# A change to a kernel

A Trainium2 kernel in raw Bass. Each change is traced through the code before it is run; then its result is given, and at the end why.

## The inputs

The reference program's inputs, by name, type and shape:

~~~text
x: float32 [6250, 128]
src: int32 [100000]
dst: int32 [100000]
edge_attr_128: float32 [100000, 128]
edge_attr_16: float32 [100000, 16]
edge_weight: float32 [100000]
L0_gnn_Wm1: float32 [306, 128]
L0_gnn_bm1: float32 [128]
L0_gnn_Wm2: float32 [128, 128]
L0_gnn_bm2: float32 [128]
L0_gnn_Wm3: float32 [128, 128]
L0_gnn_bm3: float32 [128]
L0_gnn_Wu1: float32 [256, 128]
L0_gnn_bu1: float32 [128]
L0_gnn_Wu2: float32 [128, 128]
L0_gnn_bu2: float32 [128]
L0_gnn_Wi1: float32 [128, 128]
L0_gnn_bi1: float32 [128]
L0_gnn_Wi2: float32 [128, 128]
L0_gnn_bi2: float32 [128]
L1_gnn_att_w: float32 [1, 384]
L1_gnn_att_b: float32 [1]
~~~

## The kernel

This version passes the check below. Parts that the changes do not touch are left out, as marked.

~~~python
import math
N, E, H = 6250, 100000, 128
P = 128
NB = 49
NP = NB * P
ME = 512
M = 196
LASTB = E - ME
DUP = M * ME - E
TR = 6400
K = 4
RAD = 50
GRP = 4
W = 78
TOP = NP - W
FULL = NB - 1
NE, NGP, NOD = 8, 6, 4
NRD, NVAL, NQW = 6, 3, 4
NWN, NO2, NPR = 4, 4, 2
NCT, NCO, NCP = 7, 6, 3
RC = H + 3
GROUPS = ((62, 6, 504, 408), (51, 5, 404, 324), (39, 4, 296, 232), (27, 3, 188, 148), (17, 2, 104, 80))
NG = len(GROUPS)
FIRST = [sum(q[0] for q in GROUPS[:i]) for i in range(NG)]
LAST = [sum(q[0] for q in GROUPS[:i + 1]) - 1 for i in range(NG)]
# ... lines 26 to 31 stand in the diff
    return next(i for i in range(NG) if m <= LAST[i])
def make_units():
    out = []
    for g, (_, k, _, _) in enumerate(GROUPS):
        nb = min(3, 6 // k)
        out += [(g, b, min(nb, NB - b), 0, k) for b in range(0, NB, nb)]
    return out
def make_nodes():
    done = [min(M, math.ceil(math.sqrt(2 * P * (j + 1) / N) * E / ME) + 2) for j in range(NPAIR - 2)] + [M, M]
# ... lines 41 to 45 left out
NDONE, NTICK = make_nodes()
# ... lines 47 to 58 left out
NQ, NM = P - W, N // (P - W)
NLK = 5
assert NQ * NM == N and NM <= P - 3
def limits():
    low = [2 * P * sum(1 for k in NDONE[:-2] if k <= m) for m in range(M)]
    high = [FREE - W if m < NFREE else 2 * EARLY * P - W if m < NEARLY else TOP for m in range(M)]
# ... lines 65 to 69 left out
def make_ticks():
    ticks = {}
    first = 0
    for g in range(NG):
        n = sum(1 for q in UNITS if q[0] == g) + (SKIP if g == 0 else 0)
        if g < NG - 1:
            a = max(LAST[g] + 7, RL + (BATCH[1][1] - BATCH[1][0] + 1) // 2 + 13)
            d = LAST[g + 1] + 7 - a
            for j in range(n):
                ticks.setdefault(a + j * d // n, []).append(first + j)
        else:
            ticks.setdefault(M + 5, []).extend(range(first, first + n + 2))
        first += n
# ... lines 83 to 87 left out
def make_fills():
    out = []
    for g, (_, k, mn, mnl) in enumerate(GROUPS):
        for r in range(mn, k * P, 28):
            out.append((g, 0, FULL, r, min(r + 28, k * P)))
        out.append((g, FULL, NB, mnl, k * P))
# ... lines 94 to 100 stand in the diff
    def __init__(self, e, met=(), base=()):
        self.e, self.met, self.base = e, dict(met), dict(base)
    def wait_ge(self, sem, value):
        if value > 0:
            value += self.base.get(sem.name, 0)
        if self.met.get(sem.name, 0) < value:
            self.e.wait_ge(sem, value)
            self.met[sem.name] = value
class Region:
    def __init__(self, t, size):
        self.t, self.size, self.off = t, size, 0
    def take(self, shape, dt, words):
        assert self.off + words <= self.size
        v = self.t[:, self.off:self.off + words]
        self.off += words
        if dt is not None:
            v = v.bitcast(dt)
        if len(shape) == 2:
            v = v.rearrange("p (a b) -> p a b", a=shape[0])
        if len(shape) == 3:
            v = v.rearrange("p (a b c) -> p a b c", a=shape[0], b=shape[1])
        return v
PRO = ("z0", "zx", "z1", "brow", "cst", "risrc", "ridst", "ld", "c0", "c1", "b3", "r0", "rt", "r1", "r2", "xt", "xtc",
       "r3", "bsr", "relrow", "rd", "rb", "rel", "flag", "c2", "wt", "c3", "wready", "pp", "pv", "qp", "qv", "tp", "tq",
       "acc0", "lim") + tuple(f"pt{i}" for i in range(6))
LAYER = (tuple(f"rb{i}" for i in range(3)) + tuple(f"qw{i}" for i in range(NQW)) + tuple(f"gp{i}" for i in range(NGP))
         + tuple(f"wb{i}" for i in range(4))
         + ("rsq", "rad", "oh", "od", "otd", "cnt", "h1p", "h1", "h2p", "h2", "w", "acch", "zacch", "rks", "rk", "rkm", "rkr",
# ... lines 129 to 138 left out
def gnn_kernel(nc, A, out):
# ... lines 140 to 142 left out
    f32, bf16, i32 = mybir.dt.float32, mybir.dt.bfloat16, mybir.dt.int32
    ALU, ACT, AX = mybir.AluOpType, mybir.ActivationFunctionType, mybir.AxisListType
    V, S, T, G, SP = nc.vector, nc.scalar, nc.tensor, nc.gpsimd, nc.sync
    COEFF = -0.5 / (10.0 / 49.0) ** 2
    ctx = ExitStack()
    with ctx:
# ... lines 149 to 154 left out
        def take(reg, shape, dt=f32):
            n = 1
            for k in shape:
                n *= k
            return reg.take(shape, None if dt == f32 else dt, n // 2 if dt == bf16 else n)
        s = {n: ctx.enter_context(nc.semaphore(n)) for n in PRO + LAYER + NODES + ROWS + REST}
        g = dict(zip(GENERAL, [s[n] for n in REST] + [s[n] for n in PRO if n in USED]))
        banks = [ctx.enter_context(nc.psum_tensor(f"bank{i}", [P, 512], f32)) for i in range(8)]
        rx, rt, ra = region("rx", 6400), region("rt", NP), region("ra", NB * (H + 2) + NP)
# ... lines 164 to 168 left out
        ident, iota = cst[:, 0:128], cst[:, 128:256]
        thr, wcol, dummy, noff, pcol, noffu, pcolk, onec = (cst[:, 256 + i:257 + i] for i in range(8))
# ... lines 171 to 174 left out
        lo = {k: sb("lo_" + k, [P, 4, M]) for k in "sd"}
        hi = {k: sb("hi_" + k, [P, 4, M]) for k in "sd"}
# ... lines 177 to 195 left out
        acc = sb("acc", [P, 3, NB])
# ... lines 197 to 202 left out
        ltb = sb("ltb", [P, P], bf16)
        okv = sb("okv", [P, 3 * NG + 3])
        okr = sb("okr", [1, 1], i32)
        ring = region("ring", 17408)
        zerof = rx.t[:, NB * H:(NB + 1) * H]
        ptab, qtab = dr("ptab", [NP, H]), dr("qtab", [NP, H])
        reld = dr("reld", [2 * P, ME], bf16)
        srcq = dr("srcq", [2 * P, ME], bf16)
        atab, btab = dr("atab", [NP]), dr("btab", [NP])
        bpar = dr("bpar", [NP, 3], bf16)
        gtab = [dr(f"gtab{i}", [NB * CAP[i] + (4 * P if i else RE * ME), RC]) for i in range(NG)]
        tabs = {k: [dr(f"tab_{k}{i}", [TR, H]) for i in range(K)] for k in ("s", "h", "d")}
        rows = take(ra, [2, 2, 512], i32)
        rlo, rhi = take(ra, [2, 512], i32), take(ra, [2, 512], i32)
# ... lines 217 to 220 left out
        ra.off = NB * (H + 2) + FREE
        brow, bres, bpart = take(ra, [3, H])[0:1], take(ra, [2, 3 * H])[0:1], take(ra, [3, 3 * H], bf16)[0:1]
        mn, mx, bs = take(ra, [2]), take(ra, [2]), take(ra, [2])
        bsr = take(ra, [2, P])
        ones1 = take(ra, [1])
        assert ra.off <= NB * (H + 2) + FREE + NGP * 4 * H
        ra.off = NB * (H + 2) + FREE + NGP * 4 * H
        relrow, qrow = [take(ra, [2, ME], bf16) for _ in range(2)]
        stp, stq = [[take(ring, [4, H]) for _ in range(13)] for _ in range(2)]
# ... lines 230 to 235 stand in the diff
        def doubled(t):
            return t[:, 0:DUP // P, M - 1], t[0:DUP % P, DUP // P:DUP // P + 1, M - 1]
        def prologue_sp(e):
            for j, nm in enumerate(("bm2", "bu1", "bi2")):
# ... lines 240 to 242 left out
            for _, name, u in SETS:
                for e0, n, p0, j in ((0, P, 0, 0), (P * ME, 67, 0, 1), (LASTB, 1, 67, 1)):
                    SP.dma_start(rows[p0:p0 + n, u, j, :], A[name][e0:e0 + n * ME].rearrange(
                        "(m e) -> m e", e=ME)).then_inc(s["ri" + name], 16)
# ... lines 247 to 256 left out
            SP.dma_start(attw[:, :, :].rearrange("p a f -> p (a f)"),
                         A["L1_gnn_att_w"].to_broadcast([P, 3 * H])).then_inc(s["ld"], 16)
            SP.dma_start(attb[:, :], A["L1_gnn_att_b"].rearrange("(o f) -> o f", o=1).to_broadcast(
# ... lines 260 to 264 left out
            for k in range(3):
                SP.dma_start(bias3[k:k + 1, :, :].rearrange("o a f -> o (a f)"), bpart[0:1, k, :]).then_inc(s["b3"], 16)
# ... lines 267 to 271 left out
            e.wait_ge(s["relrow"], 2)
            for n, m0 in SPANS:
                SP.dma_start(reld[m0:m0 + n, :], relrow[0:n, m0 // P, :]).then_inc(s["rd"], 16)
# ... lines 275 to 279 left out
            e.wait_ge(s["relrow"], 3)
            for n, m0 in SPANS:
                SP.dma_start(srcq[m0:m0 + n, :], qrow[0:n, m0 // P, :]).then_inc(s["rd"], 16)
# ... lines 283 to 287 left out
        def prologue_act(e):
# ... lines 289 to 296 left out
            for t in range(14):
                q = t
                if q < 13:
                    nq = min(4, NB - 4 * q)
                    e.wait_ge(s["xt"], q + 1)
                    S.copy(xT[:, 4 * q * P:(4 * q + nq) * P], banks[5 + q % 2][:, 0:nq * P]).then_inc(s["xtc"], 1)
# ... lines 303 to 313 left out
        def prologue_dve(e):
# ... lines 315 to 323 left out
            V.tensor_copy(iotab[:, :], iota).then_inc(s["c0"], 1)
# ... lines 325 to 334 left out
            for k, name, u in SETS:
                e.wait_ge(s["ri" + name], RI)
                e.wait_ge(s["r0"], 4 * u)
                V.tensor_single_scalar(rlo, rows[:, u], 127, ALU.bitwise_and).then_inc(s["r0"], 1)
                V.tensor_single_scalar(rhi, rows[:, u], 7, ALU.logical_shift_right).then_inc(s["r0"], 1)
                e.wait_ge(s["r0"], 4 * u + 2)
                e.wait_ge(s["rt"], 4 * u)
                V.tensor_copy(rlf, rlo).then_inc(s["r0"], 1)
                V.tensor_copy(rhf, rhi).then_inc(s["r0"], 1)
                for n, m0 in SPANS:
                    for dstc in (lo[k], hi[k]):
                        e.wait_ge(s["rt"], nt + 1)
                        V.tensor_copy(dstc[:, :, m0:m0 + n], banks[1 + nt % 4][:, :].rearrange(
                            "p (s m) -> p s m", s=4)[:, :, 0:n]).then_inc(s["r1"], 1)
                        nt += 1
            e.wait_ge(s["r1"], 8)
            V.scalar_tensor_tensor(out=mds0, in0=hi["s"][:, :, :], scalar=128.0, in1=lo["s"][:, :, :],
                                   op0=ALU.mult, op1=ALU.add).then_inc(s["r2"], 1)
            V.scalar_tensor_tensor(out=rel[:, :, :], in0=hi["d"][:, :, :], scalar=128.0, in1=lo["d"][:, :, :],
                                   op0=ALU.mult, op1=ALU.add).then_inc(s["r2"], 1)
            e.wait_ge(s["r2"], 1)
            V.tensor_copy(gis[:, :, :], mds0).then_inc(s["r2"], 1)
            e.wait_ge(s["r2"], 3)
            for t in (lo["s"], hi["s"], lo["d"], hi["d"]):
                for v in doubled(t):
                    V.memset(v, -1.0).then_inc(s["r2"], 1)
            V.tensor_scalar(ltb[:, :], iota, pcol, None, ALU.is_gt).then_inc(s["r2"], 1)
            V.tensor_reduce(mn, rows[:, 1], AX.X, ALU.min).then_inc(s["r3"], 1)
            V.tensor_reduce(mx, rows[:, 1], AX.X, ALU.max).then_inc(s["r3"], 1)
            e.wait_ge(s["r3"], 2)
            V.tensor_scalar(bs, mn, float(TOP), None, ALU.min).then_inc(s["r3"], 1)
            e.wait_ge(s["r3"], 3)
            V.tensor_copy(bsr, bs.rearrange("p (a o) -> p a o", o=1).to_broadcast([P, 2, P])).then_inc(s["r3"], 1)
            for j in range(2):
                V.tensor_scalar(relrow[:, j, :], rows[:, 1, j, :], bs[:, j:j + 1], None, ALU.subtract).then_inc(s["relrow"], 1)
            V.tensor_tensor(mx, mx, bs, ALU.subtract).then_inc(s["r3"], 1)
            e.wait_ge(s["r3"], 5)
            V.tensor_scalar(mx, mx, float(W - 1), None, ALU.is_gt).then_inc(s["bsr"], 1)
# ... lines 373 to 378 stand in the diff
            V.tensor_scalar(okv[0:1, 3 * NG:3 * NG + 1], banks[6][0:1, 256:257], 0.0, None, ALU.is_equal)
# ... lines 380 to 388 stand in the diff
            e.wait_ge(s["r0"], 10)
            V.tensor_copy(rlo, rlf).then_inc(s["r0"], 1)
            e.wait_ge(s["r0"], 11)
            V.tensor_single_scalar(rhi, rlo, 20, ALU.logical_shift_right).then_inc(s["r0"], 1)
            e.wait_ge(s["r0"], 12)
            V.tensor_copy(qrow, rhi).then_inc(s["relrow"], 1)
            e.wait_ge(s["b3"], 48)
# ... lines 396 to 398 left out
            V.tensor_copy(bm3r, bcol[:, 0:1].to_broadcast([P, H])).then_inc(s["c2"], 1)
# ... lines 400 to 406 left out
        def prologue_pe(e):
            nt = 0
            e.wait_ge(s["cst"], 16)
            for t in range(14):
                if t in (3, 6):
                    u = t // 6
                    e.wait_ge(s["r0"], 4 * u + 4)
                    for n, m0 in SPANS:
                        for srcr in (rlf, rhf):
                            e.wait_ge(s["r1"], nt - 3)
# ... lines 417 to 419 left out
                            i.then_inc(s["rt"], 1)
                            nt += 1
                q = t
                if q < 13:
                    e.wait_ge(s[f"pt{q // 3}"], 16)
                    e.wait_ge(s["zx"], 1)
                    e.wait_ge(s["xtc"], q - 1)
                    for j in range(min(4, NB - 4 * q)):
                        i = T.transpose(banks[5 + q % 2][:, j * P:(j + 1) * P], x_sb[:, 4 * q + j, :], ident)
                    i.then_inc(s["xt"], 1)
                q = t - 1
                if q >= 0:
                    e.wait_ge(s["pt5"], 16)
                    e.wait_ge(s["xtc"], q + 1)
# ... lines 434 to 439 left out
            e.wait_ge(s["bsr"], 1)
            e.wait_ge(s["z1"], 1)
            e.wait_ge(s["xtc"], 13)
            for j, (n, _) in enumerate(SPANS):
                T.matmul(banks[5][:, j * P:j * P + n], bsr[:, j, :], ident[:, 0:n], start=(j == 0), stop=True,
                         skip_group_check=True)
                T.matmul(banks[6][0:1, j * P:j * P + n], bs[:, j:j + 1], ident[:, 0:n], start=(j == 0), stop=True,
                         skip_group_check=True)
            for j in range(2):
                i = T.matmul(banks[6][0:1, 256:257], mx[:, j:j + 1], ones1, start=False, stop=(j == 1),
                             skip_group_check=True)
            i.then_inc(s["rb"], 1)
            e.wait_ge(s["r1"], 8)
# ... lines 453 to 471 left out
        def settled(e):
            e.wait_ge(s["r2"], 12)
# ... lines 474 to 480 left out
            e.wait_ge(s["b3"], 48)
            e.wait_ge(s["rd"], 64)
            e.wait_ge(s["xt"], 13)
# ... lines 484 to 562 left out
        iotap, attp = banks[0][:, 0:P], banks[0][:, P:2 * P]
        abp0, rlocp, rsump = banks[0][:, 2 * P:3 * P], banks[0][:, 2 * P:2 * P + NB], banks[0][:, 2 * P + 52:2 * P + 56]
        bwinp = banks[0][:, 3 * P:3 * P + W]
        rx.off = rt.off = ring.off = 0
        ra.off = NB * (H + 2) + FREE
        gp = [take(ra, [4, H]) for _ in range(NGP)]
        rad = [take(ra, [ME]) for _ in range(4)]
# ... lines 570 to 577 stand in the diff
        h1 = [take(ring, [ME]) for _ in range(2)]
        val = [take(ring, [4, H]) for _ in range(NVAL)]
        rtmp = take(ring, [4, NB])
        rtot = take(ring, [NB])
        gmm = take(ring, [3])
        drow, drow0 = take(ring, [4]), take(ring, [4])
        nu, nt_, nz, nr = [take(ring, [2, H]) for _ in range(4)]
        sqj, dotj = [[take(ring, [H]) for _ in range(2)] for _ in range(2)]
        ring.off -= 2 * H
        abq3 = take(ring, [H, 3], bf16)
        ring.off += 2 * H - 3 * H // 2
        abr = take(ring, [H])
        dearly = abr[:, 0:4 * RE].rearrange("p (s i) -> p s i", s=4)
        abq, abq0 = take(ring, [H]), take(ring, [H])
        rest0 = ring.off
        od2 = [take(ring, [4, W]) for _ in range(NO2)]
        prod = [take(ring, [4, H + W]) for _ in range(NPR)]
        bwin = [take(ring, [W]) for _ in range(NWN)]
# ... lines 596 to 601 stand in the diff
        def chunk(t, lag):
# ... lines 603 to 608 stand in the diff
            e.wait_ge(s["rp"], min(M, t - 1 - R0))
# ... lines 610 to 616 stand in the diff
                if NTICK[j] + k == t:
                    return j, PAIRS[j], len(PAIRS[j])
            return None, None, None
        def window(eng, m):
            return eng.value_load(baser[0:1, m:m + 1], min_val=0, max_val=TOP)
        def radial_load(e, q, wb, sem):
            for half in range(2):
                for c in range(2):
                    e0 = edge0(q * GRP + half * 2 + c)
                    SP.dma_start(wb[64 * half:64 * half + 64, c, :], A["edge_weight"][e0:e0 + ME].rearrange(
                        "(o e) -> o e", o=1).to_broadcast([64, ME])).then_inc(sem, 16)
# ... lines 628 to 630 left out
        def dist_load(e, i):
            e0 = edge0(i)
            SP.dma_start(rad[i % NRD][64:128, :], A["edge_weight"][e0:e0 + ME].rearrange("(o e) -> o e", o=1).to_broadcast(
                [64, ME])).then_inc(s[f"wb{i % 4}"], 16)
        def radial_exp(rd, wb):
            return S.activation(rd, wb, ACT.Exp, scale=COEFF)
# ... lines 637 to 648 left out
        def batch_act(e, t):
# ... lines 650 to 659 left out
            for b in blocks_of(u, k - 3):
                e.wait_ge(s["xn"], b + 1)
                e.wait_ge(s["sq"], b - 1)
                S.activation(sqj[b % 2], x_sb[:, b, :], ACT.Square, accum_out=nb[1][:, b:b + 1]).then_inc(s["sq"], 1)
# ... lines 664 to 667 left out
        def batch_dve(e, c, t):
# ... lines 669 to 679 left out
            for b in blocks_of(u, k - 3):
                e.wait_ge(s["xn"], b + 1)
                e.wait_ge(s["abw"], 48 * u)
                for j in range(2):
                    e.wait_ge(s["dots"], 2 * b + j - 1)
                    V.tensor_tensor_reduce(out=dotj[j], in0=x_sb[:, b, :], in1=attw[:, j, :], scale=1.0, scalar=0.0,
                                           op0=ALU.mult, op1=ALU.add, accum_out=ab[j][:, b:b + 1]).then_inc(s["dots"], 1)
# ... lines 687 to 739 left out
        def window_load(e, i):
            e.wait_ge(s["abw"], 48)
            e.wait_ge(s["dm"], i - NWN + 1)
            SP.dma_start(bwin[i % NWN], btab[bass.ds(window(SP, i), W)].rearrange("(o w) -> o w", o=1).to_broadcast(
                [P, W])).then_inc(s[f"wn{i % NWN}"], 16)
# ... lines 745 to 769 left out
        def rows_act(e, i):
            if 0 <= i < M:
# ... lines 772 to 774 left out
                if i < C1:
                    for n in range(4):
                        k = S.activation(prod[i % NPR][:, n, :], prod[i % NPR][:, n, :], ACT.Identity,
                                         accum_out=row[i % NE][:, n, H:H + 1])
# ... lines 779 to 788 left out
        def rows_read(e, r):
            i = r - 2 if r - 2 < RL - 1 else r - 3
            if 0 <= i < M and not (i == RL - 2 and r == RL + 1):
# ... lines 792 to 799 left out
                V.tensor_tensor(v, v, row_bank(i)[:, 256:256 + W], ALU.add).then_inc(s["acce"], 1)
        def rows_dve(e, r):
            i = r
            if 0 <= i < M:
# ... lines 804 to 806 left out
                V.tensor_tensor(od2[i % NO2], iotap[:, 0:W].rearrange("p (o b) -> p o b", o=1).to_broadcast([P, 4, W]),
                                rel[:, :, i:i + 1].to_broadcast([P, 4, W]), ALU.is_equal).then_inc(s["odr"], 1)
# ... lines 809 to 840 left out
        def layer_sp(e):
            settled(e)
            for k in range(NQW):
                SP.dma_start(qw[k][W:P, :], A["L0_gnn_Wm1"][256:256 + RAD, :]).then_inc(s[f"qw{k}"], 16)
            for t in TICKS:
                for i in duo_at(t, 1):
                    e.wait_ge(s["h1p"], i - NRD + 1)
# ... lines 848 to 850 left out
                if i is not None:
                    e.wait_ge(s["otd"], i - 2)
                    SP.dma_start(rb[i % 3][0:W].rearrange("p s e -> p (s e)"), reld[i:i + 1, :].to_broadcast([W, ME])).then_inc(
                        s[f"rb{i % 3}"], 16)
                i = chunk(t, 0)
                if i is not None:
                    e.wait_ge(s["h1p"], i - NQW + 1)
                    SP.dma_start(qw[i % NQW][0:W], qtab[bass.ds(window(SP, i), W), :]).then_inc(s[f"qw{i % NQW}"], 16)
                if 8 <= t < 8 + 2 * len(FILLS) and t % 2 == 0:
                    q, b0, b1, r0, r1 = FILLS[(t - 8) // 2]
                    e.wait_ge(s["pat"], 1)
                    SP.dma_start(
                        gtab[q][0:NB * CAP[q], :].rearrange("(b r) f -> b (r f)", r=CAP[q])[b0:b1, r0 * RC:r1 * RC].rearrange(
                            "b (r f) -> b r f", f=FILL * RC),
                        pat[0:b1 - b0, :].rearrange("p (o f) -> p o f", o=1).to_broadcast(
                            [b1 - b0, (r1 - r0) // FILL, FILL * RC])).then_inc(s["zf"], 16)
                if t == M + 4:
                    e.wait_ge(s["h1p"], M)
                    for b0, b1 in ZBLOCKS:
                        SP.dma_start(acce[:, b0 * P:b1 * P].rearrange("p (b f) -> p b f", f=H), zerof[:, 0:H].rearrange(
                            "p (o f) -> p o f", o=1).to_broadcast([P, b1 - b0, H])).then_inc(s["zacc"], 16)
                batch_sp(e, t)
                rows_sp(e, t - R0)
        def layer_pool(e):
            e.wait_ge(s["tp"], 13 * 16)
            e.wait_ge(s["r2"], 3)
            e.wait_ge(s["b3"], 48)
            e.wait_ge(s["rb"], 1)
            e.wait_ge(s["c1"], 5)
            e.wait_ge(s["r3"], 5)
# ... lines 881 to 890 left out
        def layer_act(e):
            settled(e)
            S.copy(acch.rearrange("p (b f) -> p b f", f=H), zerof.rearrange("p (o f) -> p o f", o=1).to_broadcast([P, NB, H]))
            S.copy(acce[:, 0:FREE].rearrange("p (b f) -> p b f", f=H), zerof.rearrange(
                "p (o f) -> p o f", o=1).to_broadcast([P, FREE // P, H])).then_inc(s["zacch"], 1)
            for t in TICKS:
                i = chunk(t, 5)
                if i is not None:
                    e.wait_ge(s["h2p"], i + 1)
                    e.wait_ge(s["w"], i - NVAL + 1)
                    S.activation(val[i % NVAL].rearrange("p s f -> p (s f)"), banks[(2, 6)[i % 2]][:, :], ACT.Silu).then_inc(
                        s["h2"], 1)
                for i in duo_at(t, 0):
                    v = rad[i % NRD][64:128, :]
                    e.wait_ge(s[f"wb{i % 4}"], 16 * (i // 4 + 1))
                    S.activation(v, v, ACT.Square, bias=noffu[64:128]).then_inc(s["rsq"], 1)
                for i in duo_at(t, -1):
                    v = rad[i % NRD][64:128, :]
                    e.wait_ge(s["rsq"], i + 1)
                    radial_exp(v, v).then_inc(s["rad"], 1)
                i = chunk(t, 3)
                if i is not None:
# ... lines 913 to 916 left out
                if j is not None:
# ... lines 918 to 922 left out
                if j is not None:
                    e.wait_ge(s["nz"], j + 1)
                    e.wait_ge(s["n1"], j)
                    S.activation(nu[:, 0:n, :], nz[:, 0:n, :], ACT.Silu).then_inc(s["nu"], 1)
                batch_act(e, t)
                rows_act(e, t - R0)
# ... lines 929 to 934 stand in the diff
            V.memset(pat, 0.0).then_inc(s["self"], 1)
            for r in row:
                V.memset(r[:, :, H + 1:H + 2], 1.0)
            for n in range(4):
                V.tensor_scalar(drow[:, n:n + 1], pcol, float(n * P + NB * CAP[NG - 1]), None, ALU.add)
                V.tensor_scalar(drow0[:, n:n + 1], pcol, float(n * P + NB * CAP[0]), None, ALU.add)
            V.memset(rtot, 0.0)
            for v in ohs:
# ... lines 943 to 945 left out
            V.scalar_tensor_tensor(out=dearly, in0=iota[:, 0:RE].rearrange("p (o i) -> p o i", o=1).to_broadcast([P, 4, RE]),
                                   scalar=float(ME), in1=drow0.rearrange("p (s o) -> p s o", o=1).to_broadcast([P, 4, RE]),
                                   op0=ALU.mult, op1=ALU.add).then_inc(s["idxe"], 1)
            V.memset(pos0[:, 0, :], 0.0).then_inc(s["rks"], 1)
            for n in range(1, 4):
                V.tensor_tensor(pos0[:, n, :], hi["s"][:, 0, :], hi["s"][:, n, :], ALU.is_equal).then_inc(s["rks"], 1)
            for j, (n, u) in enumerate(((2, 1), (3, 1), (3, 2))):
                v = rtmp.rearrange("p s b -> p (s b)")
                e.wait_ge(s["rks"], 4 + 2 * j)
                V.tensor_tensor(v, hi["s"][:, u, :], hi["s"][:, n, :], ALU.is_equal).then_inc(s["rks"], 1)
# ... lines 956 to 958 left out
            for q in range(NG):
                v = pos0[:, :, FIRST[q]:LAST[q] + 1]
                V.scalar_tensor_tensor(out=v, in0=hi["s"][:, :, FIRST[q]:LAST[q] + 1], scalar=float(CAP[q]), in1=v, op0=ALU.mult,
                                       op1=ALU.add).then_inc(s["rks"], 1)
            e.wait_ge(s["rks"], 10 + NG)
            for v, d in zip(doubled(pos0), (drow[:, 0:DUP // P], drow[0:DUP % P, DUP // P:DUP // P + 1])):
# ... lines 965 to 971 left out
            for t in TICKS:
                rows_read(e, t - R0)
                i = chunk(t, 8)
                if i is not None:
                    e.wait_ge(s["zacch"], 1)
                    e.wait_ge(s["acch"], i)
                    small_done(e, t)
                    v = acch[:, bass.ds(window(V, i), W)]
                    V.tensor_tensor(v, v, small_bank(t - 1)[:, 0:W], ALU.add).then_inc(s["acch"], 1)
                i = chunk(t, 2)
                if i is not None:
                    small_done(e, t)
                    e.wait_ge(s["tot"], i)
# ... lines 985 to 1006 stand in the diff
                i = chunk(t, 5)
                if i is not None:
                    e.wait_ge(s["w"], i - NOD + 1)
                    V.tensor_tensor(ohd[i % NOD], iotap[:, 0:W].rearrange("p (o b) -> p o b", o=1).to_broadcast([P, 4, W]),
                                    rel[:, :, i:i + 1].to_broadcast([P, 4, W]), ALU.is_equal).then_inc(s["od"], 1)
                i = chunk(t, 2)
                if i is not None:
                    q = group_of(i)
                    e.wait_ge(s["rkt"], i + 1)
                    V.tensor_tensor(rtmp, rlocp.rearrange("p (o b) -> p o b", o=1).to_broadcast([P, 4, NB]),
                                    ohs[i % 3][:, :, 0:NB], ALU.mult).then_inc(s["rkm"], 1)
# ... lines 1018 to 1044 left out
                        e.wait_ge(s["totd"], NG)
                        V.tensor_reduce(okv[0:1, 0:1], okv[0:1, 0:3 * NG + 3], AX.X, ALU.min).then_inc(s["self"], 1)
                        e.wait_ge(s["self"], 2 + NG)
                        V.tensor_copy(okr[:, :], okv[0:1, 0:1]).then_inc(s["ok"], 1)
                i = chunk(t, 2)
# ... lines 1050 to 1057 stand in the diff
                    e.wait_ge(s["n3"], j + 1)
                    V.tensor_tensor(xv, xv, banks[4][:, 0:n * P].rearrange("p (u f) -> p u f", u=n), ALU.add).then_inc(
                        s["nx"], 1)
                    e.wait_ge(s["nx"], j + 1)
                    for u, b in enumerate(bl):
# ... lines 1063 to 1065 left out
                j, bl, n = pair_at(t, 2)
                if j is not None:
                    e.wait_ge(s["n1"], j + 1)
                    e.wait_ge(s["n2"], j)
                    V.tensor_copy(nt_[:, 0:n, :], banks[4][:, 0:n * P].rearrange("p (u f) -> p u f", u=n)).then_inc(
                        s["nt"], 1)
                j, bl, n = pair_at(t, 1)
                if j is not None:
                    e.wait_ge(s["cnt"], NDONE[j])
                    e.wait_ge(s["n0"], j + 1)
                    e.wait_ge(s["nu"], j)
                    for u, b in enumerate(bl):
                        k = V.scalar_tensor_tensor(out=nz[:, u, :], in0=vbc[:, :], scalar=acc[:, 1, b:b + 1],
                                                   in1=banks[4][:, u * P:(u + 1) * P], op0=ALU.mult, op1=ALU.add)
                    k.then_inc(s["nz"], 1)
                batch_dve(e, c, t)
                rows_dve(e, t - R0)
        def layer_pe(e):
# ... lines 1084 to 1109 stand in the diff
                    first = False
                rows_pe(e, t - R0, first)
                i = chunk(t, 5)
                if i is not None:
                    bk = banks[(2, 6)[i % 2]]
                    e.wait_ge(s["h2"], i - 1)
                    T.matmul(bk[:, :], onesb[:, :], bm2r[:, :, :].rearrange("p s f -> p (s f)"), start=True, stop=False,
                             skip_group_check=True)
                    e.wait_ge(s["h1"], i + 1)
                    for n in range(4):
                        k = T.matmul(bk[:, n * P:(n + 1) * P], h1[i % 2][:, n * P:(n + 1) * P], wm2[:, :], start=False, stop=True,
                                     skip_group_check=True)
                    k.then_inc(s["h2p"], 1)
                i = chunk(t, 3)
                if i is not None:
# ... lines 1125 to 1127 left out
                    for n in range(4):
                        T.matmul(bk[:, n * P:(n + 1) * P], v[:, n, :], ident, start=(n == 0), stop=False, is_transpose=True,
                                 skip_group_check=True)
                    e.wait_ge(s["otd"], i + 1)
                    e.wait_ge(s[f"qw{i % NQW}"], 16 * (i // NQW + 2))
                    T.matmul(bk[:, :], qw[i % NQW], rad[i % NRD], start=False, stop=True, skip_group_check=True).then_inc(
                        s["h1p"], 1)
                j, bl, n = pair_at(t, 4)
                if j is not None:
# ... lines 1137 to 1139 left out
                    for u in range(n):
                        T.matmul(bk[:, u * P:(u + 1) * P], onesb[:, :], bias3[:, 2, :], start=(u == 0), stop=False,
                                 skip_group_check=True)
                        k = T.matmul(bk[:, u * P:(u + 1) * P], nr[:, u, :], wi2[:, :], start=False, stop=True,
                                     skip_group_check=True)
                    k.then_inc(s["n3"], 1)
                j, bl, n = pair_at(t, 3)
                if j is not None:
                    tables_read(e, t)
                    e.wait_ge(s["nt"], j + 1)
                    T.matmul(banks[4][:, 0:n * P], w21[:, :], nt_[:, 0:n, :], start=True, stop=True,
                             skip_group_check=True).then_inc(s["n2"], 1)
# ... lines 1152 to 1159 left out
                if j is not None:
                    e.wait_ge(s["acch"], NDONE[j])
                    e.wait_ge(s["nx"], j)
                    tables_read(e, t)
                    for u, b in enumerate(bl):
                        T.matmul(banks[4][:, u * P:(u + 1) * P], xT[:, b * P:(b + 1) * P], wu1[:, 0, :], start=(u == 0), stop=False,
                                 skip_group_check=True)
                        T.matmul(banks[4][:, u * P:(u + 1) * P], onesb[:, :], bias3[:, 1, :], start=False, stop=False,
                                 skip_group_check=True)
                        k = T.matmul(banks[4][:, u * P:(u + 1) * P], acch[:, b * P:(b + 1) * P], w31[:, :], start=False, stop=True,
                                     skip_group_check=True)
                    k.then_inc(s["n0"], 1)
                batch_pe(e, t)
        ring.off = 0
# ... lines 1174 to 1181 left out
        rt.off = 0
# ... lines 1183 to 1189 left out
        rt.off = 0
# ... lines 1191 to 1204 left out
        def rest_sp(e):
            def unit_load(u):
# ... lines 1207 to 1213 left out
                if u < N0:
                    SP.dma_start(arow[u % NCT], atab[b0 * P:(b0 + 1) * P].rearrange("(o f) -> o f", o=1).to_broadcast([P, P])).then_inc(
# ... lines 1216 to 1252 left out
        def rest_act(e):
# ... lines 1254 to 1269 left out
            e.wait_ge(s["cnt"], M + 2)
# ... lines 1271 to 1277 left out
            for h, (c0, c1) in enumerate(PARTS):
                for b in range(c0, c1):
                    e.wait_ge(s["f1"], b // 3 + 1)
                    e.wait_ge(s["sq"], NB + b - 1)
                    S.activation(sqj[b % 2], sup[:, b, :], ACT.Square, accum_out=nb[1][:, b:b + 1]).then_inc(s["sq"], 1)
# ... lines 1283 to 1290 left out
        def rest_dve(e):
            c = Chain(e, s["chain"], 1 + CHLOG + CHTAB)
            e.wait_ge(s["n0"], NPAIR)
            V.tensor_scalar(rcnt[:, 1, :], acc[:, 1, :], 1.0, None, ALU.max).then_inc(s["cnt"], 1)
            e.wait_ge(s["cnt"], M + 1)
            V.reciprocal(rcnt[:, 1, :], rcnt[:, 1, :]).then_inc(s["cnt"], 1)
# ... lines 1297 to 1307 left out
            for r in RTICKS:
# ... lines 1309 to 1320 left out
                if C1 <= i < M:
                    look_loaded(e, i)
                    V.tensor_scalar(lkr[i % NLK], lkr[i % NLK], pcolk, None, ALU.is_equal).then_inc(lk["oht"], 1)
                rows_dve(e, r)
                for k in UTICK.get(r, []):
                    u = unit_at(k)
                    if u is not None:
# ... lines 1328 to 1331 left out
                        V.tensor_tensor(o[:, 0:nt, :], iotap.rearrange("p (o b) -> p o b", o=1).to_broadcast([P, nt, P]),
                                        v[:, 0:nt, RC - 1:RC].to_broadcast([P, nt, P]), ALU.is_equal).then_inc(s["coh"], 1)
# ... lines 1334 to 1448 left out
        rx.off = rt.off = ra.off = ring.off = 0
# ... lines 1450 to 1697 left out
        def general_pe(e):
# ... lines 1699 to 1712 left out
            def scatter(j, have, count):
# ... lines 1714 to 1724 left out
                for n in range(4):
                    T.matmul(banks[5][:, n * P:(n + 1) * P], gsel[:, n, :], gval[:, n, :], start=(n == 0), stop=True,
                             skip_group_check=True)
# ... lines 1728 to 1730 left out
            for m in range(M):
# ... lines 1732 to 1735 left out
                for n in range(4):
                    T.matmul(banks[1][:, n * P:(n + 1) * P], ggp[:, n, :], ident, start=False, stop=False, skip_group_check=True)
                    i = T.matmul(banks[1][:, n * P:(n + 1) * P], ggq[:, n, :], ident, start=False, stop=True,
                                 skip_group_check=True)
                i.then_inc(g["h1p"], 1)
                e.wait_ge(g["h2"], m)
                T.matmul(banks[2][:, :], onesb[:, :], bm2r[:, :, :].rearrange("p s f -> p (s f)"), start=True, stop=False,
                         skip_group_check=True)
                e.wait_ge(g["h1"], m + 1)
                for n in range(4):
                    i = T.matmul(banks[2][:, n * P:(n + 1) * P], gh1[:, n * P:(n + 1) * P], wm2[:, :], start=False, stop=True,
                                 skip_group_check=True)
# ... lines 1748 to 1750 left out
            for j in range(M, NS):
                u = (j - M) % 2
                hot(j)
                for n in range(4):
                    i = T.matmul(banks[0][:, u * NB:(u + 1) * NB], gohl[:, n, :], gohh[:, n, 0:NB], start=False, stop=False,
                                 skip_group_check=True)
# ... lines 1757 to 1779 left out
            for m in range(M):
# ... lines 1781 to 1790 left out
                for n in range(4):
                    i = T.matmul(banks[0][:, 98:147], gohlf[:, n, :], goha[:, n, :], start=False, stop=False,
                                 skip_group_check=True)
# ... lines 1794 to 1829 left out
def consts():
# ... lines 1831 to 1838 left out
    off = np.linspace(0.0, 10.0, 50).astype(np.float32)
# ... lines 1840 to 1863 left out
~~~

## The check

Each version is built for the chip and then run in the instruction-level simulator with its race detector on. The run must end, and the outputs must be finite and agree with the reference within bounds. A version can fail by a data race, a semaphore race, a deadlock, NaN or inf, wrong values, a read of memory that it has not written, or a refusal by the build. The simulator fills memory that was never written with NaN and refuses most reads of bytes that still belong to an earlier tile.

## Change 1, to the kernel above

~~~diff
--- before.py
+++ after.py
@@ -26,6 +26,7 @@
 CAP = [q[1] * P for q in GROUPS]
 FILL = 4
 NCST = 264
+WN0 = 17408 - 2 * M
 def edge0(m):
     return min(m * ME, LASTB)
 def group_of(m):
@@ -94,7 +95,7 @@
     return out
 FILLS = make_fills()
 USED = {"z0": 2, "zx": 1, "z1": 1, "brow": 48, "cst": 16, "risrc": 48, "ridst": 48, "ld": 224, "c0": 1, "c1": 5,
-        "b3": 48, "r0": 12, "rt": 8, "r1": 8, "r2": 12, "xt": 13, "xtc": 13, "r3": 8, "bsr": 1, "relrow": 3, "rd": 64, "rb": 1,
+        "b3": 48, "r0": 12, "rt": 8, "r1": 8, "r2": 12, "xt": 13, "xtc": 13, "r3": 14, "bsr": 1, "relrow": 3, "rd": 64, "rb": 1,
         "rel": 2, "flag": 1, "c2": 5, "wt": 2, "c3": 1, "wready": 1, "pp": 13, "pv": 13, "qp": 13, "qv": 13, "tp": 208, "tq": 208,
         "acc0": 2, "lim": 16}
 class Eng:
@@ -230,6 +231,9 @@
         mds0 = take(ring, [4, M])
         lims, limok = take(ring, [2, M])[0:1], take(ring, [2, M])[0:1]
         sp1 = take(ring, [1])
+        assert ring.off <= WN0
+        ring.off = WN0
+        wlo, whi = (take(ring, [M])[0:W] for _ in range(2))
         ring.off = 0
         SETS = (("s", "src", 0), ("d", "dst", 1))
         SPANS = ((P, 0), (M - P, P))
@@ -373,6 +377,7 @@
             e.wait_ge(s["rb"], 1)
             V.tensor_tensor(rel[:, :, :], rel[:, :, :], banks[5][:, 0:M].rearrange(
                 "p (o m) -> p o m", o=1).to_broadcast([P, 4, M]), ALU.subtract).then_inc(s["r3"], 1)
+            V.tensor_scalar(wlo, banks[5][0:W, 0:M], pcol[0:W], None, ALU.add).then_inc(s["r3"], 1)
             e.wait_ge(s["r3"], 6)
             for v in doubled(rel):
                 V.memset(v, -1.0).then_inc(s["rel"], 1)
@@ -380,9 +385,19 @@
             e.wait_ge(s["lim"], 16)
             for j, sign in enumerate((ALU.is_ge, ALU.is_le)):
                 V.tensor_tensor(limok[:, j, :], banks[6][0:1, 0:M], lims[:, j, :], sign).then_inc(s["r3"], 1)
-            e.wait_ge(s["r3"], 8)
+            e.wait_ge(s["r3"], 9)
             V.tensor_reduce(okv[0:1, 3 * NG + 1:3 * NG + 3], limok, AX.X, ALU.min)
             V.tensor_copy(baser[0:1, 0:M], banks[6][0:1, 0:M]).then_inc(s["flag"], 1)
+            node, part = whi.bitcast(i32), mds0[0:W, 0, :].bitcast(i32)
+            V.tensor_copy(node, wlo).then_inc(s["r3"], 1)
+            e.wait_ge(s["r3"], 10)
+            V.tensor_single_scalar(part, node, 127, ALU.bitwise_and).then_inc(s["r3"], 1)
+            e.wait_ge(s["r3"], 11)
+            V.tensor_copy(wlo, part).then_inc(s["r3"], 1)
+            e.wait_ge(s["r3"], 12)
+            V.tensor_single_scalar(part, node, 7, ALU.logical_shift_right).then_inc(s["r3"], 1)
+            e.wait_ge(s["r3"], 13)
+            V.tensor_copy(whi, part).then_inc(s["r3"], 1)
             V.tensor_copy(rhf, rows[:, 0]).then_inc(s["r0"], 1)
             e.wait_ge(s["r0"], 9)
             V.tensor_scalar(rlf, rhf, 8389.0, None, ALU.mult).then_inc(s["r0"], 1)
@@ -570,8 +585,9 @@
         ohd = [take(ring, [4, W]) for _ in range(NOD)]
         qw = [take(ring, [H]) for _ in range(NQW)]
         rad += [take(ring, [ME]) for _ in range(NRD - 4)]
-        ohl = [take(ring, [4, P], bf16) for _ in range(2)]
-        ohh = [take(ring, [4, NB + 1], bf16) for _ in range(2)]
+        cl = [take(ring, [P]) for _ in range(2)]
+        ch = [take(ring, [NB + 1]) for _ in range(2)]
+        cw = take(ring, [4])[0:W]
         ohs = [take(ring, [4, NB + 1], bf16) for _ in range(3)]
         hsum = [take(ring, [NB + 1], bf16) for _ in range(3)]
         rb = [take(ring, [4, P], bf16) for _ in range(3)]
@@ -596,6 +612,7 @@
         row = [take(ring, [4, RC]) for _ in range(NE)]
         pat = take(ring, [FILL * RC])
         lgs = [take(ring, [4]) for _ in range(2)]
+        assert ring.off <= WN0
         TICKS = range(-6, LASTT)
         ZBLOCKS = [(b, min(b + 7, NB)) for b in range(FREE // P, NB, 7)]
         ZACC = 16 * len(ZBLOCKS)
@@ -603,6 +620,10 @@
             return t - lag if 0 <= t - lag < M else None
         def small_bank(t):
             return banks[(3, 7)[t % 2]]
+        def src_masks(i):
+            return i + 1 + max(0, i - 2)
+        def dst_masks(i):
+            return i + 1 + min(M, i + 3)
         def small_done(e, t):
             e.wait_ge(s["w"], min(M, t - 7))
             e.wait_ge(s["rk"], min(M, t - 1))
@@ -610,7 +631,7 @@
         def small_free(e, t):
             e.wait_ge(s["acch"], min(M, t - 8))
             e.wait_ge(s["tot"], min(M, t - 2))
-            e.wait_ge(s["cnt"], min(M, t - 2))
+            e.wait_ge(s["cnt"], min(M, t - 5))
             e.wait_ge(s["acce"], min(M, t - R0 - 2))
         def pair_at(t, k):
             for j in range(NPAIR):
@@ -929,6 +950,7 @@
         def layer_dve(e):
             c = Chain(e, s["chain"])
             settled(e)
+            e.wait_ge(s["r3"], 14)
             V.tensor_copy(iotap, iota).then_inc(s["acc0"], 1)
             V.tensor_copy(attp, attw[:, 2, :]).then_inc(s["acc0"], 1)
             V.memset(acc[:, 1, :], 0.0)
@@ -985,22 +1007,27 @@
                     e.wait_ge(s["totd"], group_of(i))
                     V.tensor_tensor(rlocp, rtot, small_bank(t - 1)[:, 128:128 + NB], ALU.add).then_inc(s["rkt"], 1)
                     V.tensor_tensor(rtot, rtot, small_bank(t - 1)[:, 192:192 + NB], ALU.add).then_inc(s["tot"], 1)
+                i = chunk(t, 5)
+                if i is not None:
+                    small_done(e, t)
                     e.wait_ge(s["cnt"], i)
                     e.wait_ge(s["nz"], sum(1 for q in NTICK if q + 1 < t))
                     V.tensor_tensor(acc[:, 1, :], acc[:, 1, :], small_bank(t - 1)[:, 344:344 + NB], ALU.add).then_inc(s["cnt"], 1)
+                i = chunk(t, 3)
+                if i is not None:
+                    small_done(e, t)
+                    e.wait_ge(s["otd"], i + 1)
+                    V.tensor_scalar(cl[i % 2][0:W], iota[0:W], wlo[:, i:i + 1], None, ALU.is_equal)
+                    V.tensor_scalar(ch[i % 2][0:W, 0:NB], iota[0:W, 0:NB], whi[:, i:i + 1], cw[:, i % 4:i % 4 + 1], ALU.is_equal,
+                                    ALU.mult).then_inc(s["oh"], 1)
                 i = chunk(t, 0)
                 if i is not None:
-                    l, h, hs = ohl[i % 2], ohh[i % 2], ohs[i % 3]
-                    e.wait_ge(s["rk"], i - 1)
-                    V.tensor_tensor(l, iotap.rearrange("p (o b) -> p o b", o=1).to_broadcast([P, 4, P]),
-                                    lo["d"][:, :, i:i + 1].to_broadcast([P, 4, P]), ALU.is_equal)
-                    V.tensor_tensor(h[:, :, 0:NB], iotap[:, 0:NB].rearrange("p (o b) -> p o b", o=1).to_broadcast([P, 4, NB]),
-                                    hi["d"][:, :, i:i + 1].to_broadcast([P, 4, NB]), ALU.is_equal)
+                    hs = ohs[i % 3]
                     e.wait_ge(s["rkm"], i - 2)
                     V.tensor_tensor(hs[:, :, 0:NB], iotap[:, 0:NB].rearrange("p (o b) -> p o b", o=1).to_broadcast([P, 4, NB]),
                                     hi["s"][:, :, i:i + 1].to_broadcast([P, 4, NB]), ALU.is_equal).then_inc(s["oh"], 1)
                     e.wait_ge(s["rk"], i - 2)
-                    e.wait_ge(s["oh"], i + 1)
+                    e.wait_ge(s["oh"], src_masks(i))
                     with nc.allow_low_precision("counts up to four"):
                         V.tensor_reduce(hsum[i % 3][:, 0:NB], hs[:, :, 0:NB].rearrange("p s b -> p b s"), AX.X, ALU.add).then_inc(
                             s["rks"], 1)
@@ -1050,8 +1077,12 @@
                 if i is not None:
                     e.wait_ge(s["rad"], i + 1)
                     e.wait_ge(s[f"rb{i % 3}"], 16 * (i // 3 + 1))
-                    V.tensor_scalar(rad[i % NRD][0:W, :], rb[i % 3][0:W].rearrange("p s e -> p (s e)"), pcol[0:W], None,
-                                    ALU.is_equal).then_inc(s["otd"], 1)
+                    o, v = rad[i % NRD][0:W, :], rb[i % 3][0:W].rearrange("p s e -> p (s e)")
+                    d = DUP if i == M - 1 else 0
+                    if d:
+                        V.tensor_scalar(o[:, 0:d], v[:, 0:d], pcol[0:W], None, ALU.is_equal)
+                    V.tensor_scalar(o[:, d:ME], v[:, d:ME], pcol[0:W], 0.0, ALU.is_equal, ALU.add,
+                                    accum_out=cw[:, i % 4:i % 4 + 1]).then_inc(s["otd"], 1)
                 j, bl, n = pair_at(t, 4)
                 if j is not None:
                     xv = x_sb[:, bl[0]:bl[0] + n, :]
@@ -1084,26 +1115,28 @@
             settled(e)
             for t in TICKS:
                 first = True
+                i = chunk(t, 4)
+                if i is not None:
+                    small_free(e, t)
+                    e.wait_ge(s["oh"], dst_masks(i))
+                    T.matmul(small_bank(t)[:, 344:344 + NB], cl[i % 2][0:W], ch[i % 2][0:W, 0:NB], start=True, stop=True,
+                             skip_group_check=True)
+                    first = False
                 i = chunk(t, 7)
                 if i is not None:
                     small_free(e, t)
                     e.wait_ge(s["od"], i + 1)
                     e.wait_ge(s["h2"], i + 1)
                     for n in range(4):
-                        k = T.matmul(small_bank(t)[:, 0:W], val[i % NVAL][:, n, :], ohd[i % NOD][:, n, :], start=(n == 0),
+                        k = T.matmul(small_bank(t)[:, 0:W], val[i % NVAL][:, n, :], ohd[i % NOD][:, n, :], start=(first and n == 0),
                                      stop=(n == 3), skip_group_check=True)
                     k.then_inc(s["w"], 1)
                     first = False
                 i = chunk(t, 1)
                 if i is not None:
                     small_free(e, t)
-                    l, h = ohl[i % 2], ohh[i % 2]
-                    e.wait_ge(s["oh"], i + 1)
-                    for n in range(4):
-                        T.matmul(small_bank(t)[:, 344:344 + NB], l[:, n, :], h[:, n, 0:NB], start=(first and n == 0), stop=(n == 3),
-                                 skip_group_check=True)
                     e.wait_ge(s["rks"], 12 + NG + i + 1)
-                    T.matmul(small_bank(t)[:, 128:128 + NB], ltb[:, :], hsum[i % 3][:, 0:NB], start=False, stop=True,
+                    T.matmul(small_bank(t)[:, 128:128 + NB], ltb[:, :], hsum[i % 3][:, 0:NB], start=first, stop=True,
                              skip_group_check=True)
                     T.matmul(small_bank(t)[:, 192:192 + NB], onesb[:, :], hsum[i % 3][:, 0:NB], start=False, stop=True,
                              skip_group_check=True).then_inc(s["rk"], 1)
~~~

### Trace

1. Diff, in order.
 - `WN0 = 17408 - 2 * M` = 17016.
 - `USED["r3"]` goes from 8 to 14.
 - Prologue tiles `wlo`, `whi` are placed at ring words 17016..17407.
 - `wlo` is read from `banks[5]`, and five integer steps on `r3` follow, with scratch in `whi` and `mds0`.
 - `ohl`/`ohh` are replaced by fp32 `cl`, `ch`, `cw`.
 - `assert ring.off <= WN0`, `src_masks`, `dst_masks`.
 - `small_free` waits `cnt` at t-5.
 - `layer_dve` waits `r3` 14.
 - The `cnt` add moves to chunk(t, 5), and new masks are made at chunk(t, 3).
 - Chunk 0 loses l, h and the wait `rk` i-1.
 - The `otd` mask gains `accum_out`.
 - PE makes the count matmul first, at chunk(t, 4), and the start flags change.

2. Ring space, in words, since the new assert is close. `ohd` 1248, `qw` 512, `rad` 1024 gives 2784. `cl` 256, `ch` 100, `cw` 4 gives 3144. `ohs` 300, `hsum` 75, `rb` 768 gives 4287. `h1` 1024, `val` (NVAL=3) 1536 gives 6847. `rtmp` 196, `rtot` 49, `gmm` 3, `drow`/`drow0` 8 gives 7103. nu..nr 1024, `sqj`/`dotj` 512 gives 8639, and `abq3` restores the offset. `abr`, `abq`, `abq0` 384 gives 9023. `od2` 1248, `prod` 1648, `bwin` 312 gives 12231. `row` 4192, `pat` 524, `lgs` 8 gives 16955. That is at most 17016, with 61 words spare. The prologue uses 13312+784+784+1 = 14881, so its assert holds too. `rest0` falls from 9375 to 9023; the rest allocations (lines 1174 to 1181) are left out, so whether they depend on it is not visible.

3. `r3` count: mn, mx, bs, bsr, mx make 5; rel 6; wlo 7; limok 8 and 9; node 10; and, wlo copy, shift, whi copy make 11 to 14. This matches 14. The wait at 6 still covers rel, and the wait moved to 9 covers both limok writes and wlo.

4. Are the scratch hazards closed? `node` reads wlo after 9. The `and` waits 10. The wlo overwrite waits 11, so node's read of wlo is over. `part` is overwritten after 12, when the wlo copy has read it. `whi` is overwritten after 13, when the shift has finished reading node. `mds0` was last read by the `gis` copy, and `e.wait_ge(s["r2"], 3)` preceded. Its words 13312..14095 become `row` later; `layer_dve` waits 14 before its row memsets.

5. Does the new read of `banks[5]` meet a later PE write? It sits before the `rel` memsets on VectorE, whose queue is strict FIFO by the Trainium skill's page "TensorE: Matmul & The Clock Gate". A later wait on `rel` or `flag` would cover it. A PE wait on `r3` 6 would not, but the waits after `rb` (lines 453 to 471 and 474 to 480) are left out. Outside `general_pe`, no printed line shows such a write.

6. Values. `banks[5][p, m]` is the window base of m on every partition, and adding pcol gives the node id, at most 6193+77 = 6270. Low 7 bits and the shift give lo and hi at most 48, which is inside NB. `cl.T @ ch` has K=78, M=128, N=49: at (lo, hi) it holds the number of edges of that window slot. Counts up to 512 times one-hots are exact in fp32. Both pointer scalars of `ch` are fp32, so they share a dtype as required.

7. Last chunk: DUP = 352. The first 352 edges are repeats, the positions that `doubled` marks (columns 0 and 1, then 96 rows of column 2). The split writes `o[:, 0:352]` without accumulating and counts only 352..511. The mask is still whole, and `otd` comes after both pieces in FIFO order.

8. `oh` arithmetic. In DVE tick t the dst increment (chunk t-3) precedes the src one (chunk t). Tick 0: src_masks(0)=1. Tick 3: dst 1, src 4, total 5; src_masks(3)=4+1=5. Tick 100: src 101, dst 98, total 199; src_masks(100)=101+98=199. dst_masks(0): dst 1 plus src 3 = 4, reached in tick 3 right at the dst increment. dst_masks(195)=196+196=392, the final total. The counts agree.

9. Is `cw` fresh? It is written at tick i+2 and read at i+3 after `e.wait_ge(s["otd"], i + 1)`, which closes the same-engine stale scalar read. Slot i%4 is rewritten at i+6, well behind later `oh` waits.

10. Two-deep `cl`/`ch`: chunk i is written at DVE tick i+3; slot i-2 was read in PE tick i+2 = t-1. `small_done` waits `rk` t-1, whose increment follows the count matmul in that tick. At t=198 `rk` is capped at 196 (tick 196), yet the PE read of chunk 193 is in tick 197. Is that a race? The `w` wait is t-7=191, incremented for chunk 190 in PE tick 197 after the count matmul, so it is ordered.

11. Removed `rk` i-1: it guarded l and h, which are gone. `hs` keeps `rkm` i-2 and `hsum` keeps `rk` i-2. PE chunk 1 drops its `oh` wait but reads only `hsum`, covered by `rks`.

12. PSUM. PE tick t writes `small_bank(t)`; DVE tick t+1, chunk(t+1, 5), reads the same chunk index t-4. Bank reuse: DVE tick t-1 leaves acch t-8, tot t-2, cnt t-5 and acce t-R0-2, which are exactly the waits of `small_free`. Start flags: ticks 1..3 the prefix matmul starts; 4..199 the count matmul; 200..202 the `w` matmul. Each tick has one clear, issued first. Columns 0:78, 128:177, 192:241, 256:334, 344:393 are disjoint, and uncleared groups overwrite on clear bits.

13. Does the later `cnt` deadlock `nz`? cnt k is issued at DVE tick k+4, while acch k is issued at k+7. PE already waits acch NDONE at NTICK, which forces NTICK at least k+7; `nz` is one tick on, so cnt is ready. Last pairs: cnt 196 at tick 200, acch 196 at 203. For the count matmul and its add, PE tick t needs only DVE tick t-1 and DVE tick t needs PE tick t-1, so no cycle appears there. `rest_dve` reads acc after `nz` has waited cnt=M on the same queue.

14. Weighing: every printed count, hazard and size closes. The riskiest new accesses are the late `banks[5]` read and, among printed ones, the two-deep `cl`/`ch`, closed by `e.wait_ge(s["w"], min(M, t - 7))` with `rk`. What remains open is the unseen rest allocation against a smaller `rest0` and the unseen reuse of `banks[5]`. The forecast is that the version passes.

Verdict before the run: it passes the check (chance of passing: 77 in 100).

### Result

The version failed with a data race.

~~~text
RaceCondition: Single-core race (core 0)
READ(acc) without proper synchronization with prior op WRITE(acc) which is DVE instruction #3072, but this READ is only synchronized with DVE instructions through #3068.
Prior Instruction I-52086 : DVE TensorTensor wait:S[cnt]>=195 out=[dt.float32@acc_set+49:[[147, 128], [1, 49]]] in=[dt.float32@acc_set+49:[[147, 128], [1, 49]], dt.float32@bank7_set+344:[[512, 128], [1, 49]]] op=AluOpType.add  update:S[cnt]++1
Current Instruction I-52090 : DVE TensorScalarPtr wait:S[nu]>=21 out=[dt.float32@ring_set+7615:[[17408, 128], [1, 128]]] in=[dt.float32@vbc_set:[[128, 128], [1, 128]], dt.float32@acc_set+91:[[147, 128], [1, 1]], dt.float32@bank4_set:[[512, 128], [1, 128]]] op0=AluOpType.mult reverse0=False op1=AluOpType.add reverse1=False apply_transpose=False is_tensor_scalar_addr=False is_scalar_tensor_tensor=True is_tensor_tensor_scan=False negate_second_output=False 
~~~

## Trying a fix

The message names the `cnt` add that waits `cnt` 195: chunk 195, tick 200, writing columns 49..97 of `acc`. The read at column 91 is block 42, and `nu` 21 makes it pair 21. It waits only `cnt` `NDONE[21]` = 188, while 196 adds are issued; VectorE's waits so far reach DVE #3068, not #3072. Previously the adds ended at tick 197, and later same-tick DVE work (`oh` through tick 195, likely `rkm` at 196 and 197) carried the missing wait. Moving the add to `chunk(t, 5)` leaves ticks 198 to 200 without it. Step 13 checked readiness, not the newest write. A repair must wait for every add issued by tick t, `min(M, t - 4)`. The `nz` site is the exposed reader, so the wait belongs there and the add stays put.

~~~diff
--- before.py
+++ after.py
@@ -1103,5 +1103,5 @@
                 j, bl, n = pair_at(t, 1)
                 if j is not None:
-                    e.wait_ge(s["cnt"], NDONE[j])
+                    e.wait_ge(s["cnt"], max(NDONE[j], min(M, t - 4)))
                     e.wait_ge(s["n0"], j + 1)
                     e.wait_ge(s["nu"], j)
~~~

At tick 200 the wait becomes 196, exactly the increment of #3072, so the `acc` read is ordered after the last add. All counted adds precede it on the same queue, and no PE work depends on this read before it, so no deadlock arises. Space and semaphore totals stay unchanged. The risk left is a second fault hidden behind tick 200, chiefly in the unseen rest allocations that follow the smaller `rest0`. Chance of passing: 83 in 100.

The patched version passed the check.

The run confirms that waiting for every issued add clears the race; it shows nothing of a chip, where the patched version was not run. The patch cures the fault and keeps the whole change. It adds an explicit wait where `oh`, and likely `rkm`, already covered the add, and fresh order only at ticks 198 to 200. A wait for `cnt` at i + 1 directly after the add would serve too. The `rkm` cover rested on left-out lines.

## Why change 1 failed

The rule is in the message and the Trainium skill's page "VectorE: DVE Perf Modes": queue order does not make a same-engine read-after-write safe. Before the change, waits of later same-tick stages protected the read only by accident.

Here only the checker likely objects: with bases of at least `low`, 2*128*23 = 5888 for chunk 195, column 42 (nodes 5376 to 5503) receives plus zero, so stale and new values agree.

The trace in hindsight. Step 13 went wrong. For the pair reads it treated the moved add only as a question of readiness and deadlock, and wrote "`nz` is one tick on, so cnt is ready". That a threshold of `NDONE[j]` is met says nothing about later adds that rewrite the whole row. It then placed the last add at tick 200 without asking which pair reads `acc` in or after that tick.

The printed code showed what to ask: the add covers `acc[:, 1, :]`, `pair_at(t, 1)` waits on `NDONE[j]` alone for `cnt`, and the `oh` wait that follows the add exists only while `chunk(t, 0)` does.

Step 9 applied the stale-scalar rule to `cw`, but the trace did not apply it to `acc`. Step 14 therefore wrote falsely that "every printed count, hazard and size closes" and named the wrong risks, the `banks[5]` read and the two-deep `cl`/`ch`; the patched version keeps both unchanged. Step 6 also has a wrong bound, without effect on the result: `TOP` is 6272 - 78 = 6194, so the node id can reach 6271, and hi is still at most 48.

To carry over. When an accumulating add moves to a larger lag in a pipelined loop, check every same-engine reader of the whole written range in the drain ticks, where waits of other stages that incidentally covered the add no longer run. A counter threshold that is enough for the value does not order the read after later adds.
